# Edge phase: paired input transposes with a row-split first-layer matmul, and degree normalisation done per pair of batches

A Trainium2 kernel in raw Bass, reviewed for correctness before it was run.

## The reference

~~~python
import numpy as np
import jax
import jax.numpy as jnp
def _softmax(x, axis=-1):
    return jax.nn.softmax(x, axis=axis)
def _gelu(x):
    return jax.nn.gelu(x, approximate=True)
def _silu(x):
    return jax.nn.silu(x)
def _sigmoid(x):
    return jax.nn.sigmoid(x)
def _layernorm(x, axis=-1, eps=1e-05):
    m = jnp.mean(x, axis=axis, keepdims=True)
    v = jnp.var(x, axis=axis, keepdims=True)
    return (x - m) / jnp.sqrt(v + eps)
def _scatter_add(tgt, idx, src, axis=0):
    return tgt.at[idx].add(src)
def _segment_sum(src, seg, n):
    return jax.ops.segment_sum(src, seg, n)
kernel_name = 'mk_gnn_resnorm_d1_gnn_r64_a62aba'
def setup_inputs(seed: int=0):
    np.random.seed(seed)
    _w = jnp.asarray
    def _rec_inputs():
        import jax
        import jax.numpy as jnp
        _gk = jax.random.key(seed)
        x = -0.0003713 + 1 * jax.random.normal(jax.random.fold_in(_gk, 1), (100000, 128), jnp.float32)
        src = jax.random.randint(jax.random.fold_in(_gk, 2), (50000,), 0, 100000, jnp.int32)
        dst = jnp.minimum((100000 * jax.random.uniform(jax.random.fold_in(_gk, 3), (50000,)) ** 2.0).astype(jnp.int32), 99999)
        _o = jnp.argsort(dst, stable=True)
        src = src[_o]
        dst = dst[_o]
        edge_attr_64 = 0.000155561 + 1.00019 * jax.random.normal(jax.random.fold_in(_gk, 11), (50000, 64), jnp.float32)
        return (x, src, dst, edge_attr_64)
    x, src, dst, edge_attr_64 = _rec_inputs()
    def _L0_gnn_setup():
        import jax, jax.numpy as jnp
        import numpy as np
        N, E, D, ED = (100000, 9375, 128, 64)
        RMS_EPS = 1.1920929e-07
        DEG_POWER = 0.5
        key = jax.random.key(seed)
        ks = jax.random.split(key, 12)
        s = 0.05
        return {'x': jax.random.normal(ks[0], (N, D), jnp.float32), 'edge_index': jax.random.randint(ks[1], (2, E), 0, N, jnp.int32), 'edge_attr': jax.random.normal(ks[2], (E, ED), jnp.float32), 'W1n': jax.random.normal(ks[3], (D, D), jnp.float32) * s, 'b1n': jnp.zeros((D,), jnp.float32), 'W2n': jax.random.normal(ks[4], (D, D), jnp.float32) * s, 'b2n': jnp.zeros((D,), jnp.float32), 'W1e': jax.random.normal(ks[5], (ED, D), jnp.float32) * s, 'b1e': jnp.zeros((D,), jnp.float32), 'W2e': jax.random.normal(ks[6], (D, D), jnp.float32) * s, 'b2e': jnp.zeros((D,), jnp.float32), 'gin_eps': jnp.float32(0.0), 'rms_w': jnp.ones((D,), jnp.float32)}
    _L0_gnn_all = _L0_gnn_setup()
    _L0_gnn_in = {k: v for k, v in _L0_gnn_all.items() if k in ('W1n', 'b1n', 'W2n', 'b2n', 'W1e', 'b1e', 'W2e', 'b2e', 'gin_eps', 'rms_w')}
    del _L0_gnn_all
    return {'x': x, 'src': src, 'dst': dst, 'edge_attr_64': edge_attr_64, 'L0_gnn_W1n': _L0_gnn_in['W1n'], 'L0_gnn_b1n': _L0_gnn_in['b1n'], 'L0_gnn_W2n': _L0_gnn_in['W2n'], 'L0_gnn_b2n': _L0_gnn_in['b2n'], 'L0_gnn_W1e': _L0_gnn_in['W1e'], 'L0_gnn_b1e': _L0_gnn_in['b1e'], 'L0_gnn_W2e': _L0_gnn_in['W2e'], 'L0_gnn_b2e': _L0_gnn_in['b2e'], 'L0_gnn_gin_eps': _L0_gnn_in['gin_eps'], 'L0_gnn_rms_w': _L0_gnn_in['rms_w']}
def reference(x, src, dst, edge_attr_64, L0_gnn_W1n, L0_gnn_b1n, L0_gnn_W2n, L0_gnn_b2n, L0_gnn_W1e, L0_gnn_b1e, L0_gnn_W2e, L0_gnn_b2e, L0_gnn_gin_eps, L0_gnn_rms_w):
    import jax
    import jax.numpy as jnp
    def _L0_gnn_ref(x, edge_index, edge_attr, W1n, b1n, W2n, b2n, W1e, b1e, W2e, b2e, gin_eps, rms_w):
        import jax, jax.numpy as jnp
        import numpy as np
        N, E, D, ED = (100000, 9375, 128, 64)
        RMS_EPS = 1.1920929e-07
        DEG_POWER = 0.5
        src, dst = (edge_index[0], edge_index[1])
        n = x.shape[0]
        deg = jnp.maximum(jnp.zeros((n,), x.dtype).at[dst].add(1.0), 1.0)
        edge_weight = (deg[src] * deg[dst]) ** (-DEG_POWER)
        edge_msg = jax.nn.relu(edge_attr @ W1e + b1e) @ W2e + b2e
        messages = (x[src] + edge_msg) * edge_weight[:, None]
        agg = jax.ops.segment_sum(messages, dst, num_segments=n)
        combined = (1.0 + gin_eps) * x + agg
        h = jax.nn.relu(combined @ W1n + b1n) @ W2n + b2n
        out = h + x
        out = out * jax.lax.rsqrt(jnp.mean(out * out, axis=-1, keepdims=True) + RMS_EPS) * rms_w
        return out
    edge_index = jnp.stack([src, dst])
    x = _layernorm(x + _L0_gnn_ref(x, edge_index, edge_attr_64, L0_gnn_W1n, L0_gnn_b1n, L0_gnn_W2n, L0_gnn_b2n, L0_gnn_W1e, L0_gnn_b1e, L0_gnn_W2e, L0_gnn_b2e, L0_gnn_gin_eps, L0_gnn_rms_w), axis=-1)
    return x
_drawn_inputs = setup_inputs
def setup_inputs(seed=0):
    import zlib
    import numpy as np
    out = dict(_drawn_inputs(seed))
    spreads = {'L0_gnn_b1n': (0.0, 0.413),
     'L0_gnn_b2n': (0.0, 0.1),
     'L0_gnn_b1e': (0.0, 2.0),
     'L0_gnn_b2e': (0.0, 2.0),
     'L0_gnn_rms_w': (1.0, 0.2)}
    factors = {'edge_attr_64': 6.833, 'L0_gnn_W1e': 6.826, 'L0_gnn_W2e': 5.415}
    for name, (base, spread) in spreads.items():
        noise = np.random.default_rng([zlib.crc32(name.encode()), seed]).standard_normal(out[name].shape)
        drawn = base * np.exp(spread * noise) if base else spread * noise
        out[name] = jnp.asarray(drawn.astype(out[name].dtype))
    for name, factor in factors.items():
        out[name] = (out[name] * factor).astype(out[name].dtype)
    return out
~~~

## The kernel before

This version passed the check below.

Parts that the change does not touch are left out, as marked.

~~~python
import concourse.bass as bass
from concourse import mybir
from contextlib import ExitStack
class Count:
    def __init__(self, i, per, base, first=1, last=2):
        self.i, self.per, self.base, self.first, self.last = i, per, base, first, last
    def __add__(self, k):
        return Count(self.i, self.per, self.base + k, self.first, self.last)
    def __sub__(self, k):
        return Count(self.i, self.per, self.base - k, self.first, self.last)
    def __mul__(self, k):
        return Count(self.i, self.per * k, self.base * k, self.first, self.last)
    def __floordiv__(self, k):
        assert self.per % k == 0
        return Count(self.i, self.per // k, self.base // k, self.first, self.last)
    def below(self, limit):
        lo, hi = self.per * self.first + self.base, self.per * (self.last - 1) + self.base
        assert hi < limit or lo >= limit
        return hi < limit
    def value(self):
        return self.i * self.per + self.base if self.base >= 0 else self.i * self.per - -self.base
def build(nc, x, src, dst, edge_attr, W1n, b1n, W2n, b2n, W1e, b1e, W2e, b2e, gin_eps, rms_w, out):
# ... lines 23 to 26 left out
    ALU = mybir.AluOpType
    ACT = mybir.ActivationFunctionType
    P = 128
    N, D = x.shape
    E, ED = edge_attr.shape
    RMS_EPS = 1.1920929e-07
    EPS_FLOOR = 1e-12
    LN_EPS = 1e-05
    TB = 4
    W = TB * P
    G = 7
    T = -(-E // (P * G * 2 * TB)) * G * 2 * TB
    TG = T // G
    SEG = P * TG
    BATCHES = T // TB
    GB = TG // TB
    PAIRS = BATCHES // 2
    REST = E - (G - 1) * SEG
    FULL_P, LAST_T = REST // TG, REST % TG
    assert 0 < FULL_P < P and 0 < LAST_T and TG % TB == 0 and BATCHES % 2 == 0
    NO_NODE = 2 * N
    XS = 34
    ER = 4
    SUMP = 4
    SPILL_LAG = 7
    CHUNK = 14
    STAGES = 3
    CHUNKS = T // CHUNK
    assert TG % CHUNK == 0 and T % CHUNK == 0
    DR = 4
    JOIN_STEP = 5
    JOIN_AT = 2
    ROWS = FULL_P // 32 * 32
    SKIP = 1000000.0
    BIG = 65536.0
    LOW = 2 * P
    HIGH = -(-N // LOW)
    HIGH += HIGH % 2
    CS = 4
    KEYS_AT, KEYS_TURN_AT, LISTS_AT, TURN_AT, JOINS_AT, OPS = 1, 3, 8, 40, 46, 2
    CHUNK_BITS = 2
    KCH = 1 << CHUNK_BITS
    KEYS = KCH * P
    HIGHS = -(-N // KEYS)
    DIGIT = 2048
    CANDS = -(-E // DIGIT)
    COLS = HIGHS + CANDS
    assert COLS <= W // 2 and 2 * HIGH <= HIGHS * KCH and HIGH <= W and DIGIT * CANDS < 65504
    assert E < 65504 and (N + P) * 2 < 2 ** 24
    NPP = N // P
    NREM = N - NPP * P
    BN = 16
    SPB = BN // TB
    BROWS = BN * P
    BLOCKS = -(-N // BROWS)
    LASTC = (N - (BLOCKS - 1) * BROWS) // P
    assert 0 < LASTC < BN and NREM
    STEPS = SPB * BLOCKS
    XR, AR = 4, 4
    RR, ZR = 4, 16
    OUT_LAG = 6
    OR = 4
    SPLIT = BLOCKS - 4
    MIX_ALONE, END_ALONE = 120, 104
    assert MIX_ALONE <= SPLIT * SPB and END_ALONE <= SPLIT * SPB
    agg_d = nc.dram_tensor("agg_scratch", (N + P, D), f32)
    agg_rows = agg_d[:, :]
    key_d = nc.dram_tensor("src_key_scratch", (T * P,), f16)
    spill_d = nc.dram_tensor("sums_scratch", (P, T, D), f32)
    with ExitStack() as ctx:
        def sb(name, shape, dt=f32):
            return ctx.enter_context(nc.sbuf_tensor(name, shape, dt))
        def sem(name):
            return ctx.enter_context(nc.semaphore(name))
        def sems(name, n):
            return [sem(f"{name}{i}") for i in range(n)]
        ident = sb("ident", [P, P])
        iota_i = sb("iota_i", [P, HIGH], i32)
        iota_h = sb("iota_h", [P, HIGH], f16)
        key_i = sb("key_i", [P, KCH], i32)
        key_no = sb("key_no", [P, KCH])
        iota_x = sb("iota_x", [P, COLS], f16)
        ones_b = sb("ones_b", [P, P], bf16)
        w1e = sb("w1e", [ED, D])
        w2e = sb("w2e", [D, D])
        w1n = sb("w1n", [D, D])
        w2n = sb("w2n", [D, D])
        b1e_c = sb("b1e_c", [D, 1])
        b1n_c = sb("b1n_c", [D, 1])
        rms_b = sb("rms_b", [P, D])
        eps1 = sb("eps1", [P, 1])
        eps_abs = sb("eps_abs", [P, 1])
        eps_sign = sb("eps_sign", [P, 1])
        eps_inv = sb("eps_inv", [P, 1])
        rms_eps = sb("rms_eps", [P, 1])
        ln_eps = sb("ln_eps", [P, 1])
        bias_r = sb("bias_r", [3, 2, D])
        bias_p = sb("bias_p", [3, 3, 2, D], bf16)
        bias = sb("bias", [P, 2, TB, D], bf16)
        sca_i = sb("sca_i", [P, T], i32)
        fin_i = sb("fin_i", [P, G], i32)
# ... lines 128 to 131 left out
        def sb(name, shape, dt=f32):
            return counting.enter_context(nc.sbuf_tensor(name, shape, dt))
# ... lines 134 to 139 left out
        def sb(name, shape, dt=f32):
            return listing.enter_context(nc.sbuf_tensor(name, shape, dt))
# ... lines 142 to 144 left out
        def sb(name, shape, dt=f32):
            return ctx.enter_context(nc.sbuf_tensor(name, shape, dt))
        staged = sb("staged", [P, STAGES, CHUNK, D])
        persistent, early = ctx, ctx.enter_context(ExitStack())
        def sb(name, shape, dt=f32):
            return early.enter_context(nc.sbuf_tensor(name, shape, dt))
# ... lines 151 to 158 left out
        dst_f = sb("dst_f", [P, G, TG + 2])
        high_b = sb("high_b", [BATCHES, W], f16)
        low_m = sb("low_m", [P, P])
        up_m = sb("up_m", [P, P])
# ... lines 163 to 168 left out
        block_f = sb("block_f", [1, BLOCKS])
        thr_f = sb("thr_f", [1, BLOCKS])
        tops_i = sb("tops_i", [1, G - 1], i32)
        tops_f = sb("tops_f", [1, G - 1])
        src_x = sb("src_x", [P, T], i32)
        src_top = sb("src_top", [P, T])
        cont = sb("cont", [P, T])
        length = sb("length", [P, T])
        deg = sb("deg", [P, DR, TB])
        root = sb("root", [P, 2, TB])
        ds = sb("ds", [P, 2, TB])
        digits = sb("digits", [P, KCH, COLS], f16)
        ea = sb("ea", [P, ER, 2 * TB, ED])
        highq = sb("highq", [P, ER, 2 * W], f16)
        eaT = sb("eaT", [ED, 2, W])
        stepping = early.enter_context(ExitStack())
        def sb(name, shape, dt=f32):
            return stepping.enter_context(nc.sbuf_tensor(name, shape, dt))
        steps = sb("steps", [P, CS, TB, LOW], f16)
        stepping.close()
        def sb(name, shape, dt=f32):
            return early.enter_context(nc.sbuf_tensor(name, shape, dt))
        picks = sb("picks", [P, 2, KCH, W], f16)
        summing = early.enter_context(ExitStack())
        def sb(name, shape, dt=f32):
            return summing.enter_context(nc.sbuf_tensor(name, shape, dt))
        oh_hi = sb("oh_hi", [P, CS, TB, HIGH], f16)
        cnt = sb("cnt", [P, 2, HIGH])
        cnt_i = sb("cnt_i", [P, 2, HIGH], i32)
# ... lines 198 to 206 left out
        cand_new = sb("cand_new", [P, CANDS])
        cand_own = sb("cand_own", [P, CANDS])
        cand_len = sb("cand_len", [P, CANDS])
        cand_len_i = sb("cand_len_i", [P, CANDS], i32)
        cand_low_i = sb("cand_low_i", [P, CANDS], i32)
        summing.close()
        def sb(name, shape, dt=f32):
            return early.enter_context(nc.sbuf_tensor(name, shape, dt))
        sums = sb("sums", [P, SUMP, 2 * TB, D])
        picked = sb("picked", [P, TB, COLS], f16)
        weights = sb("weights", [P, 2, TB, D])
        he = sb("he", [P, 2, W])
        msg = sb("msg", [P, 2, TB, D])
        early.close()
        def sb(name, shape, dt=f32):
            return persistent.enter_context(nc.sbuf_tensor(name, shape, dt))
        xn = sb("xn", [P, XR, BN, D])
        on = sb("on", [P, OR, BN, D])
        res = sb("res", [P, RR, TB, D])
# ... lines 226 to 244 left out
        ps = [ctx.enter_context(nc.psum_tensor(f"bank{i}", [P, 512], f32)) for i in range(8)]
# ... lines 246 to 349 left out
        def run(eng, total, unroll, step, tail=0, peel=0):
# ... lines 351 to 356 left out
            for n in range(rounds * unroll, total + tail):
                step(n, n % unroll)
        def run_nodes(eng, step, tail, alone_too=True):
            unroll = SPB * XR
            rounds = STEPS // unroll
# ... lines 362 to 378 left out
        def below(m, limit):
            return m < limit if isinstance(m, int) else m.below(limit)
        def mixed_alone(m):
            return below(m, MIX_ALONE)
# ... lines 383 to 386 left out
        def scaled_steps(n, u, lag, near):
            if not isinstance(n, int) or n < STEPS + 4:
                return [(n - lag, u - lag)] if live(n - lag, STEPS) else []
            def reached(i):
                return min(STEPS + 4 - lag + 2 * (i - STEPS - 4), i - near)
            return [(m, m) for m in range(reached(n), min(reached(n + 1), STEPS))]
        def block_loads(B, ring):
            return (B // ring + 1 + (isinstance(B, int) and B == BLOCKS - 1)) * 16
        def ag_landed(B, slot):
            return block_loads(B, AR) - 16 * (slot == 0)
        def place(n, u):
            return n // SPB, (u // SPB) % XR, (u // SPB) % AR, (u % SPB) * TB
        ZERO_FIRST, ZERO_THEN = 8, 20
        ZERO_AHEAD = len(agg_zeroed)
        ZERO_TILES = -(-NPP // BN)
        ZERO_DMAS = ZERO_TILES + 2
        WEIGHTS = 8
        COUNTS = ((0, 1), (6, 7))
        def count_bank(b, j):
            return ps[COUNTS[b % 2][j // 2]][:, j % 2 * (W // 2):j % 2 * (W // 2) + COLS]
        DST_DMAS = G + 2
        ROW_BANKS = ((2, 3), (4, 5), (6, 7))
        def pair_rows(q):
            return max(0, min(2 * TB, LAST_T - q * 2 * TB)) if q * 2 < GB else 0
        def ea_dmas(q):
            return 1 if q * 2 >= GB else 3 if pair_rows(q) else 2
        def ea_loaded(b):
            q = b // 2
            return 16 * sum(ea_dmas(k) for k in range(q % ER, q + 1, ER))
        ag_zero = agg_d[0:NPP * P, :].rearrange("(p i) d -> p i d", p=P)
        def block_rows(t, B):
            lo, w = (N - BROWS * (B + 1), BN) if B < BLOCKS - 1 else (NREM, LASTC)
            return t[lo:lo + w * P, :].rearrange("(p i) d -> p i d", p=P)
        def store_step(eng, B, o, k):
# ... lines 421 to 425 left out
        def _(sp):
# ... lines 427 to 434 left out
                src_rows(0, P, s, TG, src_rest)
            sp.wait_ge(zero_set, 1)
            sp.wait_ge(dst_in, DST_DMAS * 16)
            def zero(first, last):
                for k in range(first, min(last, ZERO_TILES)):
                    c, w = k * BN, min(BN, NPP - k * BN)
                    need(sp, agg_zeroed[k % ZERO_AHEAD], 16 * (k // ZERO_AHEAD))
                    sp.dma_start(ag_zero[:, c:c + w, :], zeros[:, 0:w, :]).then_inc(agg_zeroed[k % ZERO_AHEAD], 16)
            zero(0, 2)
            for o, i in ((w1e[:, :], W1e), (w2e[:, :], W2e), (w1n[:, :], W1n), (w2n[:, :], W2n),
                         (b1e_c[:, :], b1e.rearrange("(p o) -> p o", o=1)),
                         (b1n_c[:, :], b1n.rearrange("(p o) -> p o", o=1)),
                         (rms_b[:, :], rms_w.rearrange("(o d) -> o d", o=1).partition_broadcast(P)),
                         (eps1[:, :], gin_eps.rearrange("(o d) -> o d", o=1).partition_broadcast(P))):
                sp.dma_start(o, i).then_inc(wts_in, 16)
            sp.dma_start(tops_i[:, :], bass.AP(dst.tensor, SEG - 1, [[SEG, 1], [SEG, G - 1]]),
                         allow_slow_non_contiguous=True).then_inc(tops_in, 16)
            sp.dma_start(cand_i[:, :], bass.AP(dst.tensor, 0, [[0, P], [DIGIT, CANDS]]),
                         allow_slow_non_contiguous=True).then_inc(cand_in, 16)
            for k, b2 in ((0, b2e), (1, b2n)):
                sp.dma_start(bias_r[:, k, :], b2.rearrange("(o d) -> o d", o=1).partition_broadcast(3)).then_inc(bias_in, 16)
# ... lines 456 to 459 left out
            def row_loads(q):
                need(sp, picks_ready, (q - ER + 1) * 2)
                sp.dma_start(highq[:, q % ER, :],
                             key_d[q * 2 * W:(q + 1) * 2 * W].rearrange("(o c) -> o c", o=1).partition_broadcast(P)
                             ).then_inc(highq_in[q % ER], 16)
            def edge_loads(q):
                s, first, v = q * 2 // GB, q * 2 * TB % TG, pair_rows(q)
                def rows(lo, hi, n):
                    sp.dma_start(ea[lo:hi, q % ER, 0:n, :].rearrange("p t d -> p (t d)"),
                                 bass.AP(edge_attr.tensor, ((G - 1 - s) * SEG + lo * TG + first) * ED,
                                         [[TG * ED, hi - lo], [1, n * ED]])).then_inc(ea_in[q % ER], 16)
                need(sp, eaT_done, (q - ER + 1) * 2)
                if s > 0:
                    rows(0, P, 2 * TB)
                else:
                    rows(0, 112, 2 * TB)
                    rows(112, FULL_P, 2 * TB)
# ... lines 477 to 483 left out
            sp.wait_ge(ea_padded, 1)
            for q in range(ER):
                row_loads(q)
                edge_loads(q)
            zero(ZERO_THEN, ZERO_TILES)
            sp.dma_start(agg_d[NPP * P:N, :], zeros[0:NREM, 0, :]).then_inc(agg_zeroed[ZERO_TILES % ZERO_AHEAD], 16)
            sp.dma_start(agg_d[N:N + P, :], zeros[:, 0, :]).then_inc(agg_zeroed[(ZERO_TILES + 1) % ZERO_AHEAD], 16)
            for q in range(ER, PAIRS):
                edge_loads(q)
                row_loads(q)
                if q >= SPILL_LAG:
                    spill(q - SPILL_LAG)
            def load_block(tile, slot, whole, B, landed):
                if B == BLOCKS - 1:
                    sp.dma_start(tile[:, slot, 0:LASTC, :], block_rows(whole, B)).then_inc(landed, 16)
                    sp.dma_start(tile[0:NREM, slot, LASTC, :], whole[0:NREM, :]).then_inc(landed, 16)
                else:
                    sp.dma_start(tile[:, slot, :, :], block_rows(whole, B)).then_inc(landed, 16)
            sp.wait_ge(msg_ready, 2 * XS + SPB * XR)
# ... lines 503 to 540 left out
        def _(pool):
# ... lines 542 to 592 left out
            def join(s):
# ... lines 594 to 600 left out
                pool.indirect_dma_start(out=agg_rows, out_offset=bass.IndirectOffsetOnAxis(ap=fin_i[:, s:s + 1], axis=0),
                                        in_=joined[:, s, :], in_offset=None, bounds_check=N + P - 1,
                                        oob_is_err=True, compute_op=ALU.add).then_inc(group_done, 16)
            def scatter_on(t):
                if t >= TG and t % TG == JOIN_AT:
# ... lines 606 to 620 left out
            def node_step(n, u):
# ... lines 622 to 631 left out
                for m, w in scaled_steps(n, u, 18, 15):
# ... lines 633 to 636 left out
                    v, B, o, h = w % ZR, m // SPB, (w // SPB) % OR, (w % SPB) * TB
                    tiles = range(TB - 1 if not isinstance(B, int) or B < SPLIT else 2)
                    if isinstance(B, int) and B == BLOCKS - 1:
                        tiles = ()
# ... lines 641 to 653 left out
        def _(act):
# ... lines 655 to 665 left out
            act.wait_ge(consts, 4)
            act.activation(iota_h[:, :], iota_i[:, :], ACT.Copy).then_inc(iota_set, 1)
            act.wait_ge(dst_cols, 1)
            act.wait_ge(iota_set, 1)
            def count_step(b):
                s = b % CS
                need(act, counted, b - CS + 1)
                for j in range(TB - 1):
                    act.activation(steps[:, s, j, :], iota_h[:, 0:LOW], ACT.Sign,
                                   bias=dst_step[:, b * TB + j:b * TB + j + 1]).then_inc(steps_ready, 1)
            for b in range(BATCHES):
                count_step(b)
                if b == KEYS_AT:
                    act.wait_ge(src_parts, 1)
                    act.activation(src_key[:, :], src_key_i[:, :], ACT.Copy).then_inc(src_cols, 1)
                    act.activation(src_top[:, :], src_top_i[:, :], ACT.Copy).then_inc(src_cols, 1)
                if b == KEYS_AT + 2:
                    act.activation(dst_f[:, :, :], dst_x[:, :, :], ACT.Copy).then_inc(dst_set, 1)
                if b == KEYS_AT + 3:
                    act.wait_ge(high_turned, 1)
                    act.activation(high_b[:, :], ps[2][0:BATCHES, :], ACT.Copy).then_inc(high_ready, 1)
            def take_inputs(b, u):
                act.wait_ge(eaT_done, at(b + 1))
                need(act, h_done, b - 1)
                act.activation(eaT[:, u % 2, :], ps[2][0:ED, :], ACT.Copy).then_inc(eaT_ready, 1)
            def edge_step(b):
                m, r = b - 3, (b - 3) % 2
                if 0 <= m < BATCHES:
                    act.wait_ge(root_ready, m + 1)
                    need(act, weighed, m - 1)
                    act.activation(ds[:, r, :], root[:, r, :], ACT.Copy, scale=eps_inv[:, 0:1]).then_inc(ds_ready, 1)
                if b < BATCHES:
                    act.wait_ge(h_done, b + 1)
                    need(act, m_done, b - 1)
                    if b == 0:
                        act.wait_ge(digits_ready, 1)
                    act.activation(he[:, b % 2, :], ps[3][:, :], ACT.Relu, bias=b1e_c[:, 0:1]).then_inc(h_ready, 1)
                if 0 <= m < BATCHES:
                    act.wait_ge(msg_ready, m + 1)
                    act.wait_ge(ds_ready, m + 1)
                    need(act, summed, (m - 1) * TB)
                    for j in range(TB):
                        last = act.activation(weights[:, r, j, :], msg[:, r, j, :], ACT.Copy,
                                              scale=ds[:, r, j:j + 1])
                    last.then_inc(weighed, 1)
                if b + 1 < BATCHES:
                    take_inputs(b + 1, b + 1)
                m, r = b - 2, (b - 2) % 2
                if 0 <= m < BATCHES:
                    act.wait_ge(deg_ready, m + 1)
                    need(act, ds_ready, m - 1)
                    act.activation(root[:, r, :], deg[:, m % DR, :], ACT.Sqrt).then_inc(root_ready, 1)
                if b >= GB + JOIN_STEP and (b - JOIN_STEP) % GB == 0:
                    s = (b - JOIN_STEP) // GB - 1
                    act.wait_ge(tails_summed, s + 1)
                    act.activation(joined[:, s, :], ps[3][:, 0:D], ACT.Copy).then_inc(joined_ready, 1)
            act.wait_ge(eps_ready, 1)
            act.wait_ge(wts_in, 16 * WEIGHTS)
            take_inputs(0, 0)
            for b in range(BATCHES + JOIN_STEP + 1):
                edge_step(b)
            def root_variance(k, c):
                act.wait_ge(variance_ready, at(k + 1))
                need(act, rstd_ready, k - 1)
                act.activation(spread[:, c % 2, :], variance[:, c % 2, :], ACT.Sqrt, bias=ln_eps[:, 0:1],
                               scale=1.0 / D).then_inc(spread_ready, 1)
            def node_step(n, u):
                m, v, s = n - 6, (u - 6) % ZR, (u - 6) % 4
                if live(m, STEPS):
                    act.wait_ge(ssq_ready, at(m + 1))
                    need(act, z_ready, m - 3)
                    act.activation(rms[:, s, :], ssq[:, v // SPB, s * TB:s * TB + TB], ACT.Sqrt, bias=rms_eps[:, 0:1],
                                   scale=1.0 / D).then_inc(rms_ready, 1)
                m, s = n - 2, (u - 2) % 2
                if live(m, STEPS):
                    act.wait_ge(cT_done, at(m + 1))
                    need(act, hn_done, m - 1)
                    act.activation(cT[:, s, :], ps[s][:, :], ACT.Copy).then_inc(cT_ready, 1)
                m, s = n - 3, (u - 3) % 2
                if live(m, STEPS):
                    act.wait_ge(hn_done, at(m + 1))
                    need(act, o_done, m - 1)
                    act.activation(hn[:, s, :], ps[2 + s][:, :], ACT.Relu, bias=b1n_c[:, 0:1]).then_inc(hn_ready, 1)
                k, c = (n - 16) // SPB, ((u - 16) // SPB) % 4
                if u % SPB == 0 and live(k, BLOCKS) and not late(k):
# ... lines 751 to 763 left out
                for m, w in scaled_steps(n, u, 20, 16):
                    v, B, o, h = w % ZR, m // SPB, (w // SPB) % OR, (w % SPB) * TB
                    share = 3 if ended_alone(m) else 1 if not isinstance(B, int) or B < SPLIT else 2 if B < BLOCKS - 2 else 1 if B < BLOCKS - 1 else 2 if m < STEPS - 1 else 0
                    act.wait_ge(offset_ready, at(B + 1))
                    if h == 0:
                        need(act, out_sent[o], B // OR * 16)
                    for j in range(TB - share, TB):
                        last = act.activation(on[:, o, h + j, :], z[:, v, j, :], ACT.Identity,
                                              bias=offset[:, v // SPB, h + j:h + j + 1],
                                              scale=rstd[:, v // SPB, h + j:h + j + 1])
                    if share:
                        last.then_inc(fin_last, 1)
# ... lines 776 to 779 left out
        def _(dve):
# ... lines 781 to 786 left out
            dve.memset(zeros[:, :, :], 0.0).then_inc(zero_set, 1)
            dve.memset(ea[ROWS:P, :, :, :], 0.0).then_inc(ea_padded, 1)
            dve.memset(rms_eps[:, :], RMS_EPS)
            link(dve.memset(ln_eps[:, :], LN_EPS * RMS_EPS))
# ... lines 791 to 881 left out
            def make_joins():
# ... lines 883 to 959 left out
                yield
                dve.wait_ge(wts_in, 16 * WEIGHTS)
                link(dve.tensor_scalar(eps1[:, :], eps1[:, :], 1.0, None, ALU.add))
                yield
# ... lines 964 to 972 left out
                yield
                dve.reciprocal(eps_inv[:, :], eps1[:, :]).then_inc(eps_ready, 1)
                yield
            lists, joins = make_lists(), make_joins()
            def count_step(b):
                s = b % CS
                need(dve, counted, b - CS + 1)
                for j in range(TB):
                    t = b * TB + j
                    if j < TB - 1:
                        dve.tensor_scalar(oh_hi[:, s, j, :], iota_h[:, :], dst_hi[:, t:t + 1], None,
                                          ALU.is_equal).then_inc(high_hot, 1)
                    else:
                        dve.tensor_scalar(steps[:, s, j, :], iota_h[:, 0:LOW], dst_low[:, b:b + 1], 0.5,
                                          ALU.is_ge, ALU.subtract)
                        dve.tensor_scalar(oh_hi[:, s, j, :], iota_h[:, :], dst_hi[:, t:t + 1], 2.0,
                                          ALU.is_equal, ALU.mult).then_inc(high_hot, 1)
                    if j % (TB // OPS) == 0 and LISTS_AT <= b:
                        next(lists if b < JOINS_AT else joins, None)
            for b in range(BATCHES):
                if b == TURN_AT:
# ... lines 994 to 1012 left out
            def pick_column(b, c):
                return dve.tensor_scalar(picks[:, b % 2, c, :], highq[:, b // 2 % ER, b % 2 * W:(b % 2 + 1) * W], key_no[:, c:c + 1], None, ALU.is_equal)
            def pick_columns(b):
                dve.wait_ge(highq_in[0], 16)
# ... lines 1017 to 1032 left out
                                digit_i[:, half, :].rearrange("p (h a) -> p a h", a=2))
            for c in range(KCH):
                last = dve.scalar_tensor_tensor(digits[:, c, HIGHS:COLS], cand_key[:, :], key_no[:, c:c + 1], cand_len[:, :],
                                                ALU.is_equal, ALU.mult)
            last.then_inc(digits_ready, 1)
            dve.memset(sums[:, SUMP - 1, 2 * TB - 1, :], 0.0)
            def degree(b, j):
                if j == 0:
                    dve.wait_ge(first_counted, b + 1)
                    need(dve, root_ready, b - DR + 1)
                if j == TB // 2:
                    dve.wait_ge(second_counted, b + 1)
                return dve.scalar_tensor_tensor(picked[:, j, :], iota_x[:, :], src_top[:, b * TB + j:b * TB + j + 1],
                                                count_bank(b, j), ALU.is_equal, ALU.mult,
                                                accum_out=deg[:, b % DR, j:j + 1])
            def floor_degrees(b):
                dve.wait_ge(deg_picked, b + 1)
                dve.scalar_tensor_tensor(deg[:, b % DR, :], deg[:, b % DR, :], 1.0, length[:, b * TB:(b + 1) * TB],
                                         ALU.max, ALU.mult).then_inc(deg_floored, 1)
            def invert_degrees(b):
                dve.wait_ge(deg_floored, b + 1)
                dve.reciprocal(deg[:, b % DR, :], deg[:, b % DR, :]).then_inc(deg_ready, 1)
            def sum_tile(b, j):
                t, q, k = b * TB + j, b // 2 % SUMP, b % 2 * TB + j
                if j == 0:
                    dve.wait_ge(weighed, b + 1)
                if k == 0 and b // 2 >= SUMP:
                    dve.wait_ge(spilled[b // 2 % 2], 16 * ((b // 2 - SUMP) // 2 + 1))
                    if b // 2 * 2 - 2 * SUMP + 2 in range(GB, BATCHES, GB):
                        dve.wait_ge(tails_summed, (b // 2 * 2 - 2 * SUMP + 2) // GB)
                need(dve, summed, t)
# ... lines 1064 to 1066 left out
            def messages(b):
                s = b % 2
                dve.wait_ge(xs_in[b % XS], (b // XS + 1) * 16 * TB)
                dve.wait_ge(m_done, b + 1)
                need(dve, weighed, b - 1)
                dve.tensor_tensor(msg[:, s, :, :].rearrange("p j d -> p (j d)"), ps[4 + s][:, :],
                                  xs[:, b % XS, :, :].rearrange("p j d -> p (j d)"), ALU.add).then_inc(msg_ready, 1)
            for b in range(BATCHES + 4):
                picking, found, mixed, adding = b + 1 < BATCHES, 0 <= b - 1 < BATCHES, 0 <= b - 2 < BATCHES, b >= 4
                if picking:
                    dve.wait_ge(highq_in[(b + 1) // 2 % ER], ((b + 1) // (2 * ER) + 1) * 16)
                    need(dve, second_counted, b)
                for c in range(3 + TB):
                    if picking and c < KCH:
                        column = pick_column(b + 1, c)
                        if c == KCH - 1:
                            column.then_inc(picks_ready, 1)
                    if found:
                        if c == 0:
                            degree(b - 1, 2)
                        if c == 1:
                            degree(b - 1, 3).then_inc(deg_picked, 1)
                        if c == 2:
                            floor_degrees(b - 1)
                        if c == 3:
                            invert_degrees(b - 1)
                    if b < BATCHES:
                        if c == 4:
                            degree(b, 0)
                        if c == 5:
                            degree(b, 1).then_inc(first_picked, 1)
                    if adding and 2 <= c < 2 + TB and (b - 4) * TB + c - 2 < T:
                        sum_tile(b - 4, c - 2)
                    if mixed and c == 2 + TB:
# ... lines 1101 to 1104 left out
            def invert_spread(k, c):
                dve.wait_ge(spread_ready, at(k + 1))
                need(dve, fin_last, (k - 3) * SPB)
                dve.reciprocal(rstd[:, c, :], spread[:, c % 2, :]).then_inc(rstd_ready, 1)
            def set_offset(k, c):
                dve.wait_ge(rstd_ready, at(k + 1))
# ... lines 1111 to 1132 left out
            def node_step(n, u):
                m, s = n - 4, (u - 4) % RR
                if live(m, STEPS):
# ... lines 1136 to 1139 left out
                    dve.tensor_tensor(res[:, s, :, :].rearrange("p j d -> p (j d)"), ps[4 + s % 2][:, :],
                                      xn[:, xsl, h:h + TB, :].rearrange("p j d -> p (j d)"),
                                      ALU.add).then_inc(res_ready, 1)
                chain(n, u, 13, 1, True, set_variance)
                chain(n, u, 15, 3, True, set_offset)
                k, c = (n - 12) // SPB, ((u - 12) // SPB) % 2
                if u % SPB == 0 and live(k, BLOCKS):
# ... lines 1147 to 1205 left out
                if late(m // SPB) and m < STEPS:
                    B, o, h = m // SPB, ((u - 16) // SPB) % OR, ((u - 16) % SPB) * TB
                    dve.wait_ge(rstd_ready, B + 1)
                    need(dve, out_sent[o], B // OR * 16)
                    for j in (0, 1) if B == BLOCKS - 1 else (2,):
                        last = dve.tensor_scalar(on[:, o, h + j, :], z[:, v, j, :],
                                                 neg_mean[:, v // SPB, h + j:h + j + 1],
# ... lines 1213 to 1218 left out
        def _(pe):
# ... lines 1220 to 1250 left out
            pe.wait_ge(cand_found, 1)
            pe.matmul(ps[6][:, 0:CANDS], ones_f[:, :], cand_own[:, :], start=True, stop=True).then_inc(cand_summed, 1)
            def pick_counts(b, s, half):
                pe.wait_ge(picks_ready, b + 1)
                pe.wait_ge(digits_ready, 1)
                need(pe, deg_picked if half else first_picked, b - 1)
                for tile in range(half * TB // 2, (half + 1) * TB // 2):
                    for c in range(KCH):
                        last = pe.matmul(count_bank(b, tile), picks[:, s, c, tile * P:(tile + 1) * P], digits[:, c, :],
                                         start=c == 0, stop=c == KCH - 1)
                last.then_inc(second_counted if half else first_counted, 1)
            def turn_inputs(b, u):
                pe.wait_ge(ea_in[b // 2 % ER], ea_loaded(b))
                for j in range(TB):
                    last = pe.transpose(ps[2][0:ED, j * P:(j + 1) * P], ea[:, b // 2 % ER, b % 2 * TB + j, :],
                                        ident[:, :])
                last.then_inc(eaT_done, 1)
            def edge_step(b, u):
                s, r = u % 2, (u - 1) % 2
                if live(b, BATCHES):
                    pe.wait_ge(eaT_ready, at(b + 1))
                    need(pe, h_ready, b)
                    need(pe, joined_ready, (b - 1 - JOIN_STEP) // GB)
                    pe.matmul(ps[3][:, :], w1e[:, :], eaT[:, s, :], start=True, stop=True).then_inc(h_done, 1)
                if live(b + 1, BATCHES):
                    turn_inputs(b + 1, u + 1)
                if live(b, BATCHES):
                    pick_counts(b, s, 0)
                if live(b - 1, BATCHES):
                    need(pe, msg_ready, b - 2)
                    pe.matmul(ps[4 + r][:, :], ones_b[:, :], bias[:, 0, :, :].rearrange("p j d -> p (j d)"),
                              start=True, stop=False)
                    pe.wait_ge(h_ready, at(b))
                    for j in range(TB):
                        last = pe.matmul(ps[4 + r][:, j * P:(j + 1) * P], he[:, r, j * P:(j + 1) * P], w2e[:, :],
                                         start=False, stop=j == TB - 1)
                    last.then_inc(m_done, 1)
# ... lines 1288 to 1291 left out
            def join_tails(s, b):
                q, k = ((s + 1) * TG - 1) // (2 * TB) % SUMP, ((s + 1) * TG - 1) % (2 * TB)
                pe.wait_ge(summed, (s + 1) * TG)
                pe.wait_ge(h_ready, min(b + 1, BATCHES))
                pe.matmul(ps[3][:, 0:D], same[:, s, :], sums[:, q, k, :], start=True, stop=True
                          ).then_inc(tails_summed, 1)
            pe.wait_ge(consts, 11)
# ... lines 1299 to 1301 left out
            pe.wait_ge(cnt_ready, 1)
            pe.matmul(ps[4][:, 0:HIGH], change[:, :], cnt[:, 0, :], start=True, stop=False)
            pe.matmul(ps[4][:, 0:HIGH], corner[:, 0, :], cnt[:, 1, :], start=False, stop=True)
            pe.matmul(ps[5][:, 0:HIGH], change[:, :], cnt[:, 1, :], start=True, stop=False)
            pe.matmul(ps[5][:, 0:HIGH], corner[:, 1, :], cnt[:, 0, :], start=False, stop=True).then_inc(cnt_turned, 1)
            pe.wait_ge(wts_in, 16 * WEIGHTS)
            for b in range(BATCHES + JOIN_STEP + 1):
                edge_step(b, b)
# ... lines 1310 to 1312 left out
            def node_step(n, u):
                m, s = n - 4, (u - 4) % 2
                if live(m, STEPS):
                    need(pe, res_ready, m - 1)
                    pe.matmul(ps[4 + s][:, :], ones_b[:, :], bias[:, 1, :, :].rearrange("p j d -> p (j d)"),
                              start=True, stop=False)
                    pe.wait_ge(hn_ready, at(m + 1))
                    for j in range(TB):
                        last = pe.matmul(ps[4 + s][:, j * P:(j + 1) * P], hn[:, s, j * P:(j + 1) * P], w2n[:, :],
                                         start=False, stop=j == TB - 1)
                    last.then_inc(o_done, 1)
                m, s = n - 1, (u - 1) % 2
                if live(m, STEPS):
# ... lines 1326 to 1328 left out
                    for j in range(TB):
                        pe.matmul(ps[s][:, j * P:(j + 1) * P], xn[:, xsl, h + j, :], ident[:, :], is_transpose=True,
                                  start=j == 0, stop=False)
                    if isinstance(m, int) and m < SPB:
                        pe.wait_ge(ag_first[m], 16)
                    else:
                        pe.wait_ge(ag_in[asl], at(ag_landed(B, asl)))
                    for j in range(TB):
# ... lines 1337 to 1340 left out
                if live(m, STEPS):
                    pe.wait_ge(cT_ready, at(m + 1))
                    need(pe, hn_ready, m - 1)
                    pe.matmul(ps[2 + s][:, :], w1n[:, :], cT[:, s, :], start=True, stop=True).then_inc(hn_done, 1)
            run_nodes(pe, node_step, 4)
_INS = ['x', 'src', 'dst', 'edge_attr_64', 'L0_gnn_W1n', 'L0_gnn_b1n', 'L0_gnn_W2n', 'L0_gnn_b2n', 'L0_gnn_W1e',
        'L0_gnn_b1e', 'L0_gnn_W2e', 'L0_gnn_b2e', 'L0_gnn_gin_eps', 'L0_gnn_rms_w']
def kernel(**inputs):
# ... lines 1349 to 1354 left out
    for name in _INS:
# ... lines 1356 to 1358 left out
        args.append(nc.dram_tensor(f"in_{name}", a.shape, _mybir.dt.from_np(a.dtype), kind="ExternalInput").ap())
    out = nc.dram_tensor("out_0", arrays["in_x"].shape, _mybir.dt.float32, kind="ExternalOutput").ap()
# ... lines 1361 to 1364 left out
~~~

## The change

The edge features are only 64 wide, so the change turns two edge tiles with one full 128×128 transpose. It keeps two copies of `w1e` on partitions 0–63 and 64–127, and runs the first edge layer as two K=64 matmuls on separate row groups whose outputs lie in separate banks. This halves the transposes and the PSUM-to-SBUF copy of the inputs. The degree floor, reciprocal, square root and scaling are issued once per two batches, to cut small instructions on the Vector and Scalar engines.

~~~diff
--- before.py
+++ after.py
@@ -106,9 +106,9 @@
         key_i = sb("key_i", [P, KCH], i32)
         key_no = sb("key_no", [P, KCH])
         iota_x = sb("iota_x", [P, COLS], f16)
         ones_b = sb("ones_b", [P, P], bf16)
-        w1e = sb("w1e", [ED, D])
+        w1e = sb("w1e", [2 * ED, D])
         w2e = sb("w2e", [D, D])
         w1n = sb("w1n", [D, D])
         w2n = sb("w2n", [D, D])
         b1e_c = sb("b1e_c", [D, 1])
@@ -174,14 +174,14 @@
         src_top = sb("src_top", [P, T])
         cont = sb("cont", [P, T])
         length = sb("length", [P, T])
         deg = sb("deg", [P, DR, TB])
-        root = sb("root", [P, 2, TB])
-        ds = sb("ds", [P, 2, TB])
+        root = sb("root", [P, 2 * TB])
+        ds = sb("ds", [P, 2, 2 * TB])
         digits = sb("digits", [P, KCH, COLS], f16)
         ea = sb("ea", [P, ER, 2 * TB, ED])
         highq = sb("highq", [P, ER, 2 * W], f16)
-        eaT = sb("eaT", [ED, 2, W])
+        eaT = sb("eaT", [2 * ED, 2, W // 2])
         stepping = early.enter_context(ExitStack())
         def sb(name, shape, dt=f32):
             return stepping.enter_context(nc.sbuf_tensor(name, shape, dt))
         steps = sb("steps", [P, CS, TB, LOW], f16)
@@ -212,9 +212,9 @@
         summing.close()
         def sb(name, shape, dt=f32):
             return early.enter_context(nc.sbuf_tensor(name, shape, dt))
         sums = sb("sums", [P, SUMP, 2 * TB, D])
-        picked = sb("picked", [P, TB, COLS], f16)
+        picked = sb("picked", [P, 2, TB, COLS], f16)
         weights = sb("weights", [P, 2, TB, D])
         he = sb("he", [P, 2, W])
         msg = sb("msg", [P, 2, TB, D])
         early.close()
@@ -399,14 +399,16 @@
         ZERO_FIRST, ZERO_THEN = 8, 20
         ZERO_AHEAD = len(agg_zeroed)
         ZERO_TILES = -(-NPP // BN)
         ZERO_DMAS = ZERO_TILES + 2
-        WEIGHTS = 8
+        WEIGHTS = 9
         COUNTS = ((0, 1), (6, 7))
         def count_bank(b, j):
             return ps[COUNTS[b % 2][j // 2]][:, j % 2 * (W // 2):j % 2 * (W // 2) + COLS]
         DST_DMAS = G + 2
         ROW_BANKS = ((2, 3), (4, 5), (6, 7))
+        def h_bank(f):
+            return ps[2][:, W // 2:W] if f else ps[3][:, 0:W // 2]
         def pair_rows(q):
             return max(0, min(2 * TB, LAST_T - q * 2 * TB)) if q * 2 < GB else 0
         def ea_dmas(q):
             return 1 if q * 2 >= GB else 3 if pair_rows(q) else 2
@@ -440,9 +442,9 @@
                     c, w = k * BN, min(BN, NPP - k * BN)
                     need(sp, agg_zeroed[k % ZERO_AHEAD], 16 * (k // ZERO_AHEAD))
                     sp.dma_start(ag_zero[:, c:c + w, :], zeros[:, 0:w, :]).then_inc(agg_zeroed[k % ZERO_AHEAD], 16)
             zero(0, 2)
-            for o, i in ((w1e[:, :], W1e), (w2e[:, :], W2e), (w1n[:, :], W1n), (w2n[:, :], W2n),
+            for o, i in ((w1e[0:ED, :], W1e), (w1e[ED:2 * ED, :], W1e), (w2e[:, :], W2e), (w1n[:, :], W1n), (w2n[:, :], W2n),
                          (b1e_c[:, :], b1e.rearrange("(p o) -> p o", o=1)),
                          (b1n_c[:, :], b1n.rearrange("(p o) -> p o", o=1)),
                          (rms_b[:, :], rms_w.rearrange("(o d) -> o d", o=1).partition_broadcast(P)),
                          (eps1[:, :], gin_eps.rearrange("(o d) -> o d", o=1).partition_broadcast(P))):
@@ -686,36 +688,39 @@
                     act.activation(high_b[:, :], ps[2][0:BATCHES, :], ACT.Copy).then_inc(high_ready, 1)
             def take_inputs(b, u):
                 act.wait_ge(eaT_done, at(b + 1))
                 need(act, h_done, b - 1)
-                act.activation(eaT[:, u % 2, :], ps[2][0:ED, :], ACT.Copy).then_inc(eaT_ready, 1)
+                act.activation(eaT[:, u % 2, :], ps[2][:, 0:W // 2], ACT.Copy).then_inc(eaT_ready, 1)
             def edge_step(b):
                 m, r = b - 3, (b - 3) % 2
-                if 0 <= m < BATCHES:
-                    act.wait_ge(root_ready, m + 1)
-                    need(act, weighed, m - 1)
-                    act.activation(ds[:, r, :], root[:, r, :], ACT.Copy, scale=eps_inv[:, 0:1]).then_inc(ds_ready, 1)
                 if b < BATCHES:
                     act.wait_ge(h_done, b + 1)
                     need(act, m_done, b - 1)
                     if b == 0:
                         act.wait_ge(digits_ready, 1)
-                    act.activation(he[:, b % 2, :], ps[3][:, :], ACT.Relu, bias=b1e_c[:, 0:1]).then_inc(h_ready, 1)
+                    for f in range(2):
+                        last = act.activation(he[:, b % 2, :].rearrange("p (a f e) -> p f a e", f=2, e=P)[:, f, :, :],
+                                              h_bank(f).rearrange("p (a e) -> p a e", e=P), ACT.Relu, bias=b1e_c[:, 0:1])
+                    last.then_inc(h_ready, 1)
+                if 0 <= m < BATCHES and r == 0:
+                    q = m // 2
+                    act.wait_ge(deg_ready, q + 1)
+                    need(act, ds_ready, q)
+                    act.activation(root[:, :], deg[:, m % DR:m % DR + 2, :].rearrange("p b j -> p (b j)"), ACT.Sqrt
+                                   ).then_inc(root_ready, 1)
+                    act.wait_ge(root_ready, q + 1)
+                    need(act, weighed, m - 2)
+                    act.activation(ds[:, q % 2, :], root[:, :], ACT.Copy, scale=eps_inv[:, 0:1]).then_inc(ds_ready, 1)
                 if 0 <= m < BATCHES:
                     act.wait_ge(msg_ready, m + 1)
-                    act.wait_ge(ds_ready, m + 1)
+                    act.wait_ge(ds_ready, m // 2 + 1)
                     need(act, summed, (m - 1) * TB)
                     for j in range(TB):
                         last = act.activation(weights[:, r, j, :], msg[:, r, j, :], ACT.Copy,
-                                              scale=ds[:, r, j:j + 1])
+                                              scale=ds[:, m // 2 % 2, r * TB + j:r * TB + j + 1])
                     last.then_inc(weighed, 1)
                 if b + 1 < BATCHES:
                     take_inputs(b + 1, b + 1)
-                m, r = b - 2, (b - 2) % 2
-                if 0 <= m < BATCHES:
-                    act.wait_ge(deg_ready, m + 1)
-                    need(act, ds_ready, m - 1)
-                    act.activation(root[:, r, :], deg[:, m % DR, :], ACT.Sqrt).then_inc(root_ready, 1)
                 if b >= GB + JOIN_STEP and (b - JOIN_STEP) % GB == 0:
                     s = (b - JOIN_STEP) // GB - 1
                     act.wait_ge(tails_summed, s + 1)
                     act.activation(joined[:, s, :], ps[3][:, 0:D], ACT.Copy).then_inc(joined_ready, 1)
@@ -1038,21 +1043,23 @@
             dve.memset(sums[:, SUMP - 1, 2 * TB - 1, :], 0.0)
             def degree(b, j):
                 if j == 0:
                     dve.wait_ge(first_counted, b + 1)
-                    need(dve, root_ready, b - DR + 1)
+                    need(dve, root_ready, (b - DR) // 2 + 1)
                 if j == TB // 2:
                     dve.wait_ge(second_counted, b + 1)
-                return dve.scalar_tensor_tensor(picked[:, j, :], iota_x[:, :], src_top[:, b * TB + j:b * TB + j + 1],
+                return dve.scalar_tensor_tensor(picked[:, b % 2, j, :], iota_x[:, :], src_top[:, b * TB + j:b * TB + j + 1],
                                                 count_bank(b, j), ALU.is_equal, ALU.mult,
                                                 accum_out=deg[:, b % DR, j:j + 1])
+            def pair_degrees(b):
+                return deg[:, (b - 1) % DR:(b - 1) % DR + 2, :].rearrange("p b j -> p (b j)")
             def floor_degrees(b):
                 dve.wait_ge(deg_picked, b + 1)
-                dve.scalar_tensor_tensor(deg[:, b % DR, :], deg[:, b % DR, :], 1.0, length[:, b * TB:(b + 1) * TB],
+                dve.scalar_tensor_tensor(pair_degrees(b), pair_degrees(b), 1.0, length[:, (b - 1) * TB:(b + 1) * TB],
                                          ALU.max, ALU.mult).then_inc(deg_floored, 1)
             def invert_degrees(b):
-                dve.wait_ge(deg_floored, b + 1)
-                dve.reciprocal(deg[:, b % DR, :], deg[:, b % DR, :]).then_inc(deg_ready, 1)
+                dve.wait_ge(deg_floored, b // 2 + 1)
+                dve.reciprocal(pair_degrees(b), pair_degrees(b)).then_inc(deg_ready, 1)
             def sum_tile(b, j):
                 t, q, k = b * TB + j, b // 2 % SUMP, b % 2 * TB + j
                 if j == 0:
                     dve.wait_ge(weighed, b + 1)
@@ -1085,11 +1092,11 @@
                         if c == 0:
                             degree(b - 1, 2)
                         if c == 1:
                             degree(b - 1, 3).then_inc(deg_picked, 1)
-                        if c == 2:
+                        if c == 2 and b % 2 == 0:
                             floor_degrees(b - 1)
-                        if c == 3:
+                        if c == 3 and b % 2 == 0:
                             invert_degrees(b - 1)
                     if b < BATCHES:
                         if c == 4:
                             degree(b, 0)
@@ -1260,19 +1267,23 @@
                                          start=c == 0, stop=c == KCH - 1)
                 last.then_inc(second_counted if half else first_counted, 1)
             def turn_inputs(b, u):
                 pe.wait_ge(ea_in[b // 2 % ER], ea_loaded(b))
-                for j in range(TB):
-                    last = pe.transpose(ps[2][0:ED, j * P:(j + 1) * P], ea[:, b // 2 % ER, b % 2 * TB + j, :],
+                for j in range(0, TB, 2):
+                    last = pe.transpose(ps[2][:, j // 2 * P:(j // 2 + 1) * P],
+                                        ea[:, b // 2 % ER, b % 2 * TB + j:b % 2 * TB + j + 2, :].rearrange("p t d -> p (t d)"),
                                         ident[:, :])
                 last.then_inc(eaT_done, 1)
             def edge_step(b, u):
                 s, r = u % 2, (u - 1) % 2
                 if live(b, BATCHES):
                     pe.wait_ge(eaT_ready, at(b + 1))
                     need(pe, h_ready, b)
                     need(pe, joined_ready, (b - 1 - JOIN_STEP) // GB)
-                    pe.matmul(ps[3][:, :], w1e[:, :], eaT[:, s, :], start=True, stop=True).then_inc(h_done, 1)
+                    for f in range(2):
+                        last = pe.matmul(h_bank(f), w1e[f * ED:(f + 1) * ED, :], eaT[f * ED:(f + 1) * ED, s, :],
+                                         start=True, stop=True)
+                    last.then_inc(h_done, 1)
                 if live(b + 1, BATCHES):
                     turn_inputs(b + 1, u + 1)
                 if live(b, BATCHES):
                     pick_counts(b, s, 0)
~~~

## The check

The check is the build for the chip, then a run in the instruction-level simulator with its race detector on. The run must end, and the outputs must be finite and agree with the reference within bounds. The ways it can end:

A. it passes
B. a data race: two accesses to the same memory (SBUF, PSUM or DRAM) that nothing orders, a PSUM bank conflict among them
C. a semaphore race: a wait that different increments can meet, or an increment or clear that is not ordered with a wait and can change what the wait sees
D. deadlock or hang: instructions wait on each other for ever, whether the build finds the cycle, the simulator stops, or the run times out
E. NaN or inf turns up in an output or on the way
F. wrong values: finite, but they differ from the reference by more than the check allows
G. a read of memory that was never written or still holds another tile's data, or an access out of bounds
H. the build refuses the kernel: no space, an operand or instruction that the hardware rules do not allow, or a check of the builder such as low-precision accumulation
I. the chip stops the program with an error

## The review, before the run

**PSUM bank 2 (least trusted).** In the edge loop, bank 2 used to hold only the transposed inputs, and `h` lay wholly in bank 3. Now `h_bank(1)` is `ps[2][:, W // 2:W]`, while the transposes write `ps[2][:, 0:256]`.

- PE in `edge_step(b)` issues the two `h` matmuls, increments `h_done` to b+1, and goes straight to `turn_inputs(b + 1, u + 1)`. That call waits only on `ea_in`, then writes bank 2 on all 128 partitions.
- ACT in `edge_step(b)` waits for `h_done` ≥ b+1 and `m_done` ≥ b-1, then runs two Relus. The second reads bank 2, columns 256–511.
- ACT's wait on `eaT_done` ≥ b+2 comes later, in `take_inputs(b + 1)`. PE's wait on `h_ready` ≥ b+1 comes later, at the next `h` matmul.

For b=0, `h_done`=1 releases the Relus while PE issues the transposes of batch 1. Neither side waits for the other, and this repeats for b=0..96. The columns are disjoint, but bank and partitions are the same. The Trainium skill's PSUM page counts a TensorE write against a ScalarE read in one bank and quadrant as a collision even at disjoint columns. Only a detector that works purely by bytes would let it through.

**Other orders on banks 2 and 3.**
- The `h` matmul of b into bank 2 follows `eaT_ready` ≥ b+1, so the input copy is done. It also follows `h_ready` ≥ b, so the previous Relus are done.
- `join_tails` waits on `h_ready`, and the next `h` matmul waits on `joined_ready`. Safe.
- The two row groups write different banks, so they do not collide with each other.
- `start=True` clears written bits across a bank but keeps data, and nothing there is still accumulating.

**Layout.** The transpose puts tile 2a+f on partitions 64f..64f+63, columns a·128+e. The output view `"p (a f e) -> p f a e"` sends it back to tile 2a+f of `he`. Start partitions 0 and 64 match between `w1e` and `eaT`. Correct.

**Weights.** There are nine DMAs, `WEIGHTS = 9`, and the waits use `16 * WEIGHTS`. Consistent.

**Degrees.**
- `floor_degrees(b - 1)` runs for even b, with odd arguments 1..97, giving 49 increments of `deg_floored` and `deg_ready`.
- `invert_degrees` waits for `b // 2 + 1`, and ACT waits for `q + 1` with q=0..48. These match.
- Slots (b-1)%4 are 0 or 2, so a pair never wraps.
- `degree(4, 0)` needs `root_ready` ≥ 1, and `degree(6, 0)` needs 2. Correct for four slots.

**`root` and `ds`.** `root` has one slot. The next Sqrt waits for `ds_ready` ≥ q, so the earlier read is done. `ds` slot q%2 waits for `weighed` ≥ m-2, which covers both batches of pair q-2.

**`picked`.** With the self-wait on `deg_picked` only every second step, two slots are needed in the first steps, before `sum_tile` adds its waits on `summed`. The latest floor before a write of batch b covers batch b-2 in both parities. Safe.

**Deadlock.** DVE step b needs ACT step b-1, for `weighed` and `root_ready`. ACT step b-1 needs DVE step b-2 and PE step b-1, and that PE step needs only earlier steps of the others, except that `join_tails` waits for the Relus of ACT's same step, which come first there and wait only for `h` matmuls already issued and for `m_done` of an earlier step. No cycle. The last pair, m=96, is floored at DVE step 98 and used at ACT step 99, both inside their loops.

**Space and aliasing.** Per partition, `eaT` loses 2048 bytes, `picked` gains 1768 and `ds` gains 32, so the total falls. Offsets inside `early` move slightly against later node buffers. `he` still waits for `digits_ready`, and the first `picked` write follows PE's count after `digits_ready`. A small doubt remains about the unseen node buffers.

**Uninitialised reads and numerics.** The same `ea` bytes are read as before, padding included. The arithmetic is unchanged.

Chances: A 0.25, B 0.61, C 0.01, D 0.03, E 0.01, F 0.02, G 0.02, H 0.04, I 0.01.
Forecast: B.

## The result

The version failed with a data race.

~~~text
PsumBankConflict: PSUM bank conflict (core 0): Activation READ(bank2) and the earlier PE WRITE(bank2) both use PSUM bank 2, partitions 0-31, and nothing orders them: the earlier instruction is PE instruction #820 and engine Activation is only synchronized with PE instructions through #818. Two engines may not access one 2048-byte PSUM bank within the same 32-partition quadrant at the same time, reads included and whether or not their bytes overlap (here partitions 0-127 on PE and 0-127 on Activation): the bank is one single-ported RAM per partition and the hardware does not arbitrate. On trn2 the NEFF runs to completion and NRT reports TRAINIUM_NC_ERROR_TYPE_PSUM_COLLISION (NRT_EXEC_COMPLETED_WITH_ERR, code 1004), a colliding read can return corrupted data and a colliding Activation or DVE write is mostly dropped; measured for every pairing of a PE write, an Activation read or write and a DVE read or write in one block, clean across quadrants and across banks. Order the two with a semaphore wait, or put them on different banks. (neuron-cc's scheduler fences such pairs, in a pass concourse does not run; Tile serializes the accesses to each PSUM bank.)
Prior Instruction I-16393 :  PE Matmult out=[dt.float32@bank2_set+128:[[512, 128], [1, 128]]] in=[dt.float32@ident_set:[[128, 128], [1, 128]], dt.float32@ea_set+384:[[2048, 128], [1, 128]]] start_tensor_calc=True stop_tensor_calc=True is_transpose=True tile_size=(128, 128) tile_position=(0, 0)  update:S[eaT_done]++1
Current Instruction I-4793 : ACT Activation out=[dt.float32@he_set+128:[[1024, 128], [256, 2], [1, 128]]] in=[dt.float32@bank2_set+256:[[512, 128], [1, 256]], dt.float32@b1e_c_set:[[1, 128], [1, 1]], 1, 0] func=ActivationFunctionType.Relu  update:S[h_ready]++1
~~~

## The repair

A later version passed the same check. Against the failing version:

~~~diff
--- before.py
+++ after.py
@@ -395,25 +395,25 @@
         def ag_landed(B, slot):
             return block_loads(B, AR) - 16 * (slot == 0)
         def place(n, u):
             return n // SPB, (u // SPB) % XR, (u // SPB) % AR, (u % SPB) * TB
         ZERO_FIRST, ZERO_THEN = 8, 20
         ZERO_AHEAD = len(agg_zeroed)
         ZERO_TILES = -(-NPP // BN)
         ZERO_DMAS = ZERO_TILES + 2
         WEIGHTS = 9
-        COUNTS = ((0, 1), (6, 7))
+        COUNTS = (0, 1, 6)
         def count_bank(b, j):
-            return ps[COUNTS[b % 2][j // 2]][:, j % 2 * (W // 2):j % 2 * (W // 2) + COLS]
+            return ps[COUNTS[(2 * b + j // 2) % 3]][:, j % 2 * (W // 2):j % 2 * (W // 2) + COLS]
         DST_DMAS = G + 2
         ROW_BANKS = ((2, 3), (4, 5), (6, 7))
         def h_bank(f):
-            return ps[2][:, W // 2:W] if f else ps[3][:, 0:W // 2]
+            return ps[7 if f else 3][:, 0:W // 2]
         def pair_rows(q):
             return max(0, min(2 * TB, LAST_T - q * 2 * TB)) if q * 2 < GB else 0
         def ea_dmas(q):
             return 1 if q * 2 >= GB else 3 if pair_rows(q) else 2
         def ea_loaded(b):
             q = b // 2
             return 16 * sum(ea_dmas(k) for k in range(q % ER, q + 1, ER))
         ag_zero = agg_d[0:NPP * P, :].rearrange("(p i) d -> p i d", p=P)
         def block_rows(t, B):
@@ -1254,19 +1254,19 @@
                     turn_keys()
                 if b == TURN_AT:
                     turn_rows()
                 count_step(b)
             pe.wait_ge(cand_found, 1)
             pe.matmul(ps[6][:, 0:CANDS], ones_f[:, :], cand_own[:, :], start=True, stop=True).then_inc(cand_summed, 1)
             def pick_counts(b, s, half):
                 pe.wait_ge(picks_ready, b + 1)
                 pe.wait_ge(digits_ready, 1)
-                need(pe, deg_picked if half else first_picked, b - 1)
+                need(pe, first_picked if half else deg_picked, b if half else b - 1)
                 for tile in range(half * TB // 2, (half + 1) * TB // 2):
                     for c in range(KCH):
                         last = pe.matmul(count_bank(b, tile), picks[:, s, c, tile * P:(tile + 1) * P], digits[:, c, :],
                                          start=c == 0, stop=c == KCH - 1)
                 last.then_inc(second_counted if half else first_counted, 1)
             def turn_inputs(b, u):
                 pe.wait_ge(ea_in[b // 2 % ER], ea_loaded(b))
                 for j in range(0, TB, 2):
                     last = pe.transpose(ps[2][:, j // 2 * P:(j // 2 + 1) * P],
~~~

## Which parts matter

Each of these was run through the same check:

- only the part of the repair at lines 404 to 406 (from `COUNTS = ((0, 1), (6, 7))`) of the failing version: failed with a data race, as before
- only the part of the repair at lines 410 to 410 (from `return ps[2][:, W // 2:W] if f else ps[3][:, 0:W // 2]`) of the failing version: failed with a data race ("PsumBankConflict: PSUM bank conflict (core 0): PE WRITE(bank7) and the earlier Activation READ(bank7) both use PSUM bank 7, partitions 0-31, and nothing orders them: the earlier instruction is Activation instruction #314 and engine PE is only synchronized with Activation instructions through #312. Two engines may not access one 2048-byte PSUM bank within the same 32-partition quadrant at the same time, reads included and whether or not their bytes overlap (here partitions 0-127 on Activation and 0-127 on PE): the bank is one single-ported RAM per partiti")
- only the part of the repair at lines 1263 to 1263 (from `need(pe, deg_picked if half else first_picked, b - 1)`) of the failing version: failed with a data race, as before
- the repair without its part at lines 404 to 406 (from `COUNTS = ((0, 1), (6, 7))`) of the failing version: failed with a data race ("PsumBankConflict: PSUM bank conflict (core 0): PE WRITE(bank7) and the earlier Activation READ(bank7) both use PSUM bank 7, partitions 0-31, and nothing orders them: the earlier instruction is Activation instruction #314 and engine PE is only synchronized with Activation instructions through #312. Two engines may not access one 2048-byte PSUM bank within the same 32-partition quadrant at the same time, reads included and whether or not their bytes overlap (here partitions 0-127 on Activation and 0-127 on PE): the bank is one single-ported RAM per partiti")
- the repair without its part at lines 410 to 410 (from `return ps[2][:, W // 2:W] if f else ps[3][:, 0:W // 2]`) of the failing version: failed with a data race, as before
- the repair without its part at lines 1263 to 1263 (from `need(pe, deg_picked if half else first_picked, b - 1)`) of the failing version: failed with a data race ("PsumBankConflict: PSUM bank conflict (core 0): PE WRITE(bank0) and the earlier DVE READ(bank0) both use PSUM bank 0, partitions 0-31, and nothing orders them: the earlier instruction is DVE instruction #655 and engine PE is only synchronized with DVE instructions through #653. Two engines may not access one 2048-byte PSUM bank within the same 32-partition quadrant at the same time, reads included and whether or not their bytes overlap (here partitions 0-127 on DVE and 0-127 on PE): the bank is one single-ported RAM per partition and the hardware does not")

## Why

**Fault.** The change moved half of the first-layer output into the bank that receives the input transposes:

`return ps[2][:, W // 2:W] if f else ps[3][:, 0:W // 2]`

In PE's `edge_step(b)` the second `h` matmul increments `h_done`. `turn_inputs(b + 1, u + 1)` follows at once, waits only on `ea_in`, and writes two 128-column transposes into bank 2, columns 0–255. On ACT, `act.wait_ge(h_done, b + 1)` lets the two Relus of batch b go. The f=0 Relu reads bank 3; the f=1 Relu reads bank 2, columns 256–511. ACT's wait on `eaT_done` for these transposes comes later, in `take_inputs(b + 1, b + 1)`. PE's wait on `h_ready` for these Relus also comes later, before the next `h` matmul. Neither order exists when the two meet.

**The message.** The earlier access is a transpose into `bank2_set+128` that increments `eaT_done`, so it is the second of its pair. Its source `ea_set+384` is tile 384/64 = 6 of slot 0, which belongs to an odd batch (1, 9, 17, …). The ACT read is `bank2_set+256`, written to `he_set+128`, so it is f=1 of an even batch. That fits the Relu of b against the transposes of b+1. The counts fit too, if waits are not numbered: #818 is the second `h` matmul, #819 and #820 are the transposes, and ACT knows PE only through #818. The operands alone do not settle which trip it was.

Before the change, the edge loop as printed used bank 2 only for transposes and `h` lay wholly in bank 3, so the edge Relu did not read bank 2.

**Repair.** Three parts, and the runs show that each is needed.

- **Line 410**, `return ps[7 if f else 3][:, 0:W // 2]`, removes the reported conflict. Without it the failure stays as before.
- **Lines 404–406** free bank 7, which held the counts of tiles 2 and 3 of odd batches. With line 410 alone, or with 410 and 1263, PE writing bank 7 meets an ACT read of it. `pick_counts` of an odd batch writes bank 7 with no wait on that batch's `h_ready` among the lines printed. The counts now rotate over banks 0, 1 and 6, one bank per half-batch numbered 2b + half, so a bank returns after three half-batches.
- **Line 1263** makes the waits match that rotation. Half 0 of b reuses the bank of half-batch 2b − 3, the second half of b − 2, so it needs `deg_picked` ≥ b − 1. Half 1 reuses 2b − 2, the first half of b − 1, so it needs `first_picked` ≥ b. With the old waits, the first reuse (half 1 of b=1, bank 0) waits on `deg_picked` ≥ 0, which is nothing. `picks_ready` covers only the columns picked before `degree(0, 0)` and `degree(0, 1)`. The bank 0 conflict of PE against a DVE read fits this.

This is a cure: the accesses now lie in different banks, or a wait, kept or changed at line 1263, orders them. In bank 7 the next `h` matmul waits for `h_ready`, so the previous Relu has finished. The two-tile transposes, the doubled `w1e` and the pairwise degree code are unchanged in the version that passed.

Waiting for `h_ready` ≥ b + 1 before `turn_inputs(b + 1, u + 1)` would also order the pair, at the price of a PE stall; not run.

## On a chip

Yes, it can do harm: the Trainium skill's PSUM page reports that a TensorE write and a ScalarE read in one bank and quadrant raise `PSUM_COLLISION` (status 1004) even at disjoint columns, and that colliding reads mostly return wrong data. The f=0 Relu on bank 3 runs first and may let the transposes finish in time, so nothing shown says how often the two would really overlap.

## The review in hindsight

The review was right on letter, place and mechanism. The deciding step was asking what each engine had waited for at the moment both touch bank 2: `turn_inputs` "waits only on `ea_in`", while ACT's wait on `eaT_done` and PE's wait on `h_ready` both come later. It then treated the bank as the unit of conflict, not the columns, and cited the PSUM rule for disjoint columns.

The tool named the same two instructions: the transpose of the next batch and the second Relu. The range b=0..96 holds, since T = 392 and BATCHES = 98.

The quarter left for a pass rested on "a detector that works purely by bytes". The bank rule it had just cited spoke against that. The parts it closed (layout, weights count, degree slots) are unchanged in the version that passed.

## What to carry to other kernels

When a change puts a second tensor into a PSUM bank, treat the bank as one resource: list every engine that touches it, and find a wait ordering each pair even where the columns are disjoint. A wait that comes later in either engine's program does not order the pair. When banks are freed by changing a rotation, work out again which earlier use each bank now follows and move the guarding wait to it; here the new rotation with the old waits failed as well.
